# A change to a kernel

A Trainium2 kernel in Tile for eight cores. Each change is traced through the code before it is run; then its result is given, and at the end why.

## The inputs

From the reference program:

~~~python
kernel_name = 'mk_conv_preact_d1_conv_nchw384_9683d1'
_drawn_inputs = setup_float32
def setup_float32(seed: int = 0):
    np.random.seed(seed)
    _w = jnp.asarray
    def _rec_inputs():
        import jax
        import jax.numpy as jnp
        _gk = jax.random.key(0)
        x = -0.0002221 + 1 * jax.random.normal(jax.random.fold_in(_gk, 1), (16, 384, 64, 64), jnp.float32)
        return x
    x = _rec_inputs()
    def _L0_conv_setup():
        import jax, jax.numpy as jnp
        import numpy as np
        DIM = 384
        HEAD_DIM = 32
        NUM_HEADS = DIM // HEAD_DIM
        DOWN = 2
        EPS = 1e-12
        def conv1x1(x, w, b):
            y = jnp.einsum('oc,bchw->bohw', w, x)
            if b is not None:
                y = y + b[None, :, None, None]
            return y
        key = jax.random.key(0)
        ks = jax.random.split(key, 7)
        s = 1.0 / np.sqrt(DIM)
        x = jax.random.normal(ks[0], (16, DIM, 64, 64), dtype=jnp.float32)
        qk_w = jax.random.normal(ks[1], (2 * DIM, DIM), dtype=jnp.float32) * s
        qk_b = jax.random.normal(ks[2], (2 * DIM,), dtype=jnp.float32) * 0.02
        v_w = jax.random.normal(ks[3], (DIM, DIM), dtype=jnp.float32) * s
        v_b = jax.random.normal(ks[4], (DIM,), dtype=jnp.float32) * 0.02
        proj_w = jax.random.normal(ks[5], (DIM, DIM), dtype=jnp.float32) * s
        proj_b = jax.random.normal(ks[6], (DIM,), dtype=jnp.float32) * 0.02
        temperature = jnp.ones((NUM_HEADS, 1, 1), dtype=jnp.float32)
        return {'x': x, 'qk_w': qk_w, 'qk_b': qk_b, 'v_w': v_w, 'v_b': v_b, 'proj_w': proj_w, 'proj_b': proj_b, 'temperature': temperature}
    _L0_conv_all = _L0_conv_setup()
    _L0_conv_in = {k: v for k, v in _L0_conv_all.items() if k in ('qk_w', 'qk_b', 'v_w', 'v_b', 'proj_w', 'proj_b', 'temperature', )}
    del _L0_conv_all
    return {
        "x": x,
        "L0_conv_qk_w": _L0_conv_in["qk_w"],
        "L0_conv_qk_b": _L0_conv_in["qk_b"],
        "L0_conv_v_w": _L0_conv_in["v_w"],
        "L0_conv_v_b": _L0_conv_in["v_b"],
        "L0_conv_proj_w": _L0_conv_in["proj_w"],
        "L0_conv_proj_b": _L0_conv_in["proj_b"],
        "L0_conv_temperature": _L0_conv_in["temperature"],
    }
def setup_float32(seed=0):
    import zlib
    import numpy as np
    out = dict(_drawn_inputs(seed))
    spreads = {'L0_conv_temperature': (1.0, 0.6)}
    factors = {'L0_conv_qk_w': 36.521, 'L0_conv_qk_b': 64.0, 'L0_conv_v_b': 22.959}
    for name, (base, spread) in spreads.items():
        noise = np.random.default_rng([zlib.crc32(name.encode()), seed]).standard_normal(out[name].shape)
        drawn = base * np.exp(spread * noise) if base else spread * noise
        out[name] = jnp.asarray(drawn.astype(out[name].dtype))
    for name, factor in factors.items():
        out[name] = (out[name] * factor).astype(out[name].dtype)
    return out
def setup_inputs():
    return {k: jnp.asarray(v).astype(jnp.bfloat16) for k, v in setup_float32(0).items()}
~~~

## The kernel

This version passes the check below. Parts that the changes do not touch are left out, as marked.

~~~python
from concourse import bass, mybir
from concourse.libnrt import ArmIdentity, PhysicalAddress
from concourse.replica_groups import get_dma_mask_from_physical
BF = mybir.dt.bfloat16
F32 = mybir.dt.float32
ALU = mybir.AluOpType
AF = mybir.ActivationFunctionType
AX = mybir.AxisListType
ET = mybir.EngineType
C = 384
KC = 3
UPX = 1024
NU = 4
NB = 2
NPIX = 4096
NDS = 1024
FLOOR = (1e-12 / 32.0) ** 2
def input_shard_spec():
    return {"x": (("core_a", "core_b", "hbm"), None, None, None)}
def _arm_table():
    table = {}
    for k in range(512):
        arm = ArmIdentity(k, n=512)
        table[(arm.node_id_4, arm.logical)] = arm.pa
    return table
def kernel(tc, ins, outs):
# ... lines 27 to 42 left out
    ):
        recv = [
            [rp.tile([128, 2, KC, 512], BF, name=f"recv_{s}_{j}") for j in range(2)]
            for s in range(1, 8)
        ]
        def ps(name, tag, shape=(128, 512), dt=F32):
            return psp.tile(list(shape), dt, name=name, tag=tag, bufs=1)
# ... lines 50 to 53 left out
        ) as cc:
# ... lines 55 to 57 left out
            first_tile = pp.tile([128, 2, KC, 256], BF, name="x_first")
            for b in range(NB):
# ... lines 60 to 62 left out
                for j, n in enumerate(cuts):
# ... lines 64 to 66 left out
                    else:
                        t = pp.tile([128, n // h, KC, h], BF, name=f"x_{b}_{j}")[:]
# ... lines 69 to 71 left out
            def halves(b):
                out_ = []
                for t, px, n in pieces[b]:
                    h = min(n, 512)
                    out_ += [(t[:, j], px + j * h, h) for j in range(n // h)]
                return out_
            wqk = pp.tile([128, 6, C], BF, name="wqk")
            wv = pp.tile([128, KC, C], BF, name="wv")
            pw = pp.tile([128, KC, C], BF, name="pw")
            bcol = pp.tile([128, 2 * KC], BF, name="bcol")
            vbc = pp.tile([128, KC], BF, name="vbc")
            pbc = pp.tile([128, KC], BF, name="pbc")
            tcol = pp.tile([128, KC], BF, name="tcol")
            def load_x(b):
                for ap, px, n in sorted(halves(b), key=lambda h: (h[2] == 256, h[1])):
                    nc.sync.dma_start(out=ap, in_=xv[b][:, :, px : px + n])
# ... lines 88 to 101 left out
            ident = pp.tile([128, 128], BF, name="ident")
            indt = pp.tile([128, KC, 32], F32, name="indt")
            indTt = pp.tile([128, C], BF, name="indTt")
            gst = [pp.tile([128, 2, 2], BF, name=f"gs{b}") for b in range(NB)]
            first_y = pp.tile([128, 2, KC, 256], BF, name="y_first")
            ones = pp.tile([128, 512], BF, name="ones")
            negs = pp.tile([128, 128], BF, name="negs")
            xT = pp.tile([128, 2 * NU, 400], BF, name="xT")
            adiag = pp.tile([128, KC, 128], BF, name="adiag")
            wqkT = [pp.tile([128, KC, C], BF, name=f"ws{q}") for q in range(2)]
            T01 = [pp.tile([128, KC, 2, 9], F32, name=f"T{b}") for b in range(NB)]
            tkd = pp.tile([128, KC, 128], BF, name="tkd")
            tk2 = pp.tile([128, KC, 128], BF, name="tk2")
            tqr = pp.tile([128, 128], BF, name="tqr")
            tcm = pp.tile([128, KC + 1, KC], BF, name="tcm")
            tq2 = pp.tile([128, 128], BF, name="tq2")
            pTs = pp.tile([128, KC, C], BF, name="pTs")
            mask = pp.tile([128, 4, 32], F32, name="mask")
            indb = pp.tile([128, 32], BF, name="indb")
            onesf = pp.tile([128, 1], F32, name="onesf")
# ... lines 122 to 139 left out
            tcs = pp.tile([128, KC], F32, name="tcs")
            def make_indicators():
                nc.gpsimd.memset(indt[:], 1.0 / (12 * NPIX))
                nc.gpsimd.affine_select(
                    out=indt[:], in_=indt[:], compare_op=ALU.is_ge, fill=0.0,
                    base=0, pattern=[[128, KC], [-12, 32]], channel_multiplier=1,
                )
                nc.gpsimd.affine_select(
                    out=indt[:], in_=indt[:], compare_op=ALU.is_ge, fill=0.0,
                    base=11, pattern=[[-128, KC], [12, 32]], channel_multiplier=-1,
                )
                nc.gpsimd.tensor_scalar(indb[:], indt[:, 2, :], 12.0 * NPIX, None, ALU.mult)
            pbf = pp.tile([128, KC], F32, name="pbf")
            def make_indicators_t():
                nc.gpsimd.memset(indTt[:], 1.0)
                nc.gpsimd.affine_select(
                    out=indTt[:], in_=indTt[:], compare_op=ALU.is_ge, fill=0.0,
                    base=0, pattern=[[1, C]], channel_multiplier=-12,
                )
                nc.gpsimd.affine_select(
                    out=indTt[:], in_=indTt[:], compare_op=ALU.is_ge, fill=0.0,
                    base=11, pattern=[[-1, C]], channel_multiplier=12,
                )
            def warm(n, tag, cols=512):
                t = ps("warm", tag)
                for _ in range(n):
                    nc.tensor.matmul(
                        t[:, 0:cols], lhsT=ones[:, 0:128], rhs=ones[:, 0:cols], start=True, stop=True
                    )
            def copy(eng, out_, in_):
                if eng is nc.scalar:
                    nc.scalar.copy(out_, in_)
                else:
                    eng.tensor_copy(out_, in_)
            def batch(b):
                first = b == 0
                sml = nc.gpsimd if first else nc.vector
                V = nc.vector
                T = T01[b]
# ... lines 179 to 182 left out
                G = [ps(f"G{k}", f"A{k}") for k in range(KC)]
                srow = ps("srow", "C0")
                rows = [
                    wp.tile([128, KC, 256], BF, name=f"rows{i}", tag="rows", bufs=3)
# ... lines 187 to 192 left out
                def square(i, k, piece=None):
# ... lines 194 to 196 left out
                    junk = wp.tile([128, 512], BF, name=tag, tag=tag, bufs=2 if on_pool else 1)
                    for j, (ap, off, n) in enumerate(spans[proc[i]]):
# ... lines 199 to 205 left out
                        elif on_act:
                            nc.scalar.activation(dst, src, AF.Square, accum_out=acc)
                        else:
                            V.scalar_tensor_tensor(
                                out=dst, in0=src, scalar=1.0, in1=src,
                                op0=ALU.mult, op1=ALU.mult, accum_out=acc,
                            )
                def square_sum(i):
                    for j in range(2 if i == last else 4):
                        nc.tensor.matmul(
                            sqp[:, 0:32], lhsT=sqs[i][:, j * 128 : j * 128 + 128], rhs=indb[:],
                            start=(i == 0 and j == 0), stop=(i == last and j == 1), skip_group_check=True,
                        )
                def row_add(i):
                    for j, (ap, off, n) in enumerate(spans[proc[i]]):
                        rv = ap.rearrange("p k (r a w) -> p k r a w", a=2, w=64)
                        for k in range(KC):
# ... lines 223 to 225 left out
                            if i < last:
                                V.tensor_tensor(dst, rv[:, k, :, 0], rv[:, k, :, 1], ALU.add)
                            else:
                                V.scalar_tensor_tensor(
                                    out=dst, in0=rv[:, k, :, 0], scalar=1.0, in1=rv[:, k, :, 1],
                                    op0=ALU.mult, op1=ALU.add, accum_out=T[:, k, 0, 1 + j : 2 + j],
                                )
                def transp(i):
                    tp = tps[i] = ps(f"tp{i}", f"B{i % 2}")
                    for k in range(KC):
                        v = rows[i][:, k, :].rearrange("p (w e) -> p e w", e=2)
                        for j in range(2):
                            nc.tensor.matmul(
                                tp[:, k * 128 : (k + 1) * 128], lhsT=v[:, j], rhs=ident[:],
                                start=(j == 0), stop=(j == 1),
                            )
                def gram(i):
                    st, sp = i == 0, i >= 2 * NU - 2
                    skip = i == 2 * NU - 1
                    for k in range(KC):
                        nc.tensor.matmul(
                            G[k][:, k * 128 : C], lhsT=xT[:, i, k * 128 : (k + 1) * 128],
                            rhs=xT[:, i, k * 128 : C], start=st, stop=sp, skip_group_check=skip,
                        )
                        nc.tensor.matmul(
                            sqp[:, 32 + k : 33 + k], lhsT=xT[:, i, k * 128 : (k + 1) * 128],
                            rhs=xT[:, i, C : C + 1],
                            start=(st and k == 0 and not first), stop=(sp and k == KC - 1),
                            skip_group_check=True,
                        )
                    if not skip:
                        row_sums(i)
                def row_sums(i):
                    nc.tensor.matmul(
                        srow[:, 0:C], lhsT=negs[:], rhs=xT[:, i, 0:C], start=(i == 0), stop=(i == last)
                    )
                wT = [None] * KC
                def w_transpose(k, os=range(6)):
                    if wT[k] is None:
                        wT[k] = ps(f"wT{k}", ("B0", "B1", "D0")[k], (128, 2 * C), BF)
                    for o in os:
                        nc.tensor.transpose(
                            wT[k][:, o * 128 : (o + 1) * 128], wqk[:, o, k * 128 : (k + 1) * 128], ident[:]
                        )
                for i in range(2 * NU):
                    row_add(i)
                    transp(i)
                    if i == last:
                        for j in range(len(spans[proc[i]])):
                            for k in range(KC):
                                square(i, k, j)
                            if j == 0:
                                copy(nc.scalar, xT[:, i - 1, 0:C], tps[i - 1][:, 0:C])
                    else:
                        for k in range(KC):
                            square(i, k)
                        if i > 0:
                            copy(V, xT[:, i - 1, 0:C], tps[i - 1][:, 0:C])
                    if i > 0:
                        if first:
                            square_sum(i - 1)
                            if i == last:
                                square_sum(last)
                        gram(i - 1)
                if first:
                    make_indicators_t()
                    nc.gpsimd.tensor_scalar(tcs[:], tcol[:], float(2**30), None, ALU.mult)
                    nc.gpsimd.tensor_copy(pbf[:], pbc[:])
                copy(V, xT[:, last, 0:C], tps[last][:, 0:C])
                V.tensor_copy(T[:, :, 0, 0], sqp[:, 32:35])
                if first:
                    sqc = wp.tile([128, 32], F32, name="sqc", tag="sqc", bufs=1)
                    V.tensor_copy(sqc[:], sqp[:, 0:32])
                row_sums(last)
                gp = ps("gp", "D0")
                for k in range(KC):
                    nc.tensor.matmul(
# ... lines 303 to 305 left out
                    )
                if first:
                    nc.tensor.matmul(
                        gp[0:32, 17:18], lhsT=sqc[:], rhs=onesf[:], start=False, stop=True,
                        skip_group_check=True,
                    )
                gram(last)
                w_transpose(0)
                w_transpose(1)
                srow_sb = wp.tile([128, C], F32, name="srow_sb", tag="srow_sb")
                nc.scalar.copy(srow_sb[:], srow[:, 0:C])
                gs = wp.tile([32, 4], F32, name="gs", tag="gs", bufs=2)
                V.tensor_reduce(gs[:, 0:2], gp[0:32, 0:18].rearrange("p (a b) -> p a b", a=2), AX.X, ALU.add)
# ... lines 319 to 324 left out
                sc = wp.tile([128, KC], F32, name="sc", tag="sc", bufs=2)
# ... lines 326 to 330 left out
                wraw = wp.tile([128, C], BF, name="wraw", tag="wraw", bufs=1)
                nc.scalar.copy(wraw[:], wT[0][:, C : 2 * C])
                Gc = wp.tile([128, KC, C], BF, name="Gc", tag="Gc", bufs=1)
                def centre(k):
                    V.scalar_tensor_tensor(
                        out=Gc[:, k, k * 128 : C], in0=srow_sb[:, k * 128 : C], scalar=sc[:, k : k + 1],
                        in1=G[k][:, k * 128 : C], op0=ALU.mult, op1=ALU.add,
                    )
                centre(0)
                bp = ps("bp", "D1")
                for k in range(KC):
                    nc.tensor.matmul(
                        bp[:, 4 * k : 4 * k + 4], lhsT=indTt[:, k * 128 : (k + 1) * 128],
                        rhs=gst[b][:].rearrange("p a b -> p (a b)"),
                        start=True, stop=True,
                    )
                w_transpose(2)
                low = ps("low", "C0", (128, 2 * C), BF)
                if first:
                    for e in range(KC):
                        nc.tensor.transpose(
                            low[:, C + e * 128 : C + (e + 1) * 128], wv[:, e, 256:384], ident[:]
                        )
                nc.tensor.transpose(low[:, 0:128], Gc[:, 0, 128:256], ident[:])
                nc.tensor.transpose(low[:, 128:256], Gc[:, 0, 256:384], ident[:])
                mr = wp.tile([128, KC, 2], F32, name="mr", tag="mr", bufs=2)
                V.tensor_reduce(
# ... lines 358 to 361 left out
                def w_scale(eng, part, k):
                    src = wraw[:] if (part, k) == (1, 0) else wT[k][:, part * C : (part + 1) * C]
                    if eng is nc.scalar:
                        nc.scalar.activation(ws[part][:, k, :], src, AF.Copy, scale=mr[:, k, 1:2])
                    else:
                        V.tensor_scalar(ws[part][:, k, :], src, mr[:, k, 1:2], None, ALU.mult)
                uf = wp.tile([128, KC], F32, name="uf", tag="uf", bufs=2)
                ub = wp.tile([128, KC], BF, name="ub", tag="ub", bufs=2)
                sml.tensor_scalar(uf[:], sc[:], 1.0 / NPIX, None, ALU.mult)
                nm = wp.tile([128, KC, 2], BF, name="nm", tag="nm", bufs=2)
                nf = wp.tile([128, KC], F32, name="nf", tag="nf", bufs=2)
                sml.tensor_scalar(nf[:], mr[:, :, 0], -1.0, None, ALU.mult)
                sml.tensor_copy(nm[:, :, 0], nf[:])
                sml.tensor_tensor(nm[:, :, 1], nf[:], nm[:, :, 0], ALU.subtract)
                H = [wp.tile([128, KC, C], BF, name=f"H{p}", tag=f"H{p}", bufs=1) for p in range(2)]
                E = [wp.tile([128, KC, C], BF, name=f"E{p}", tag=f"E{p}", bufs=1) for p in range(2)]
                hp = [None, None]
                def h_one(part, k, c):
                    nc.tensor.matmul(
                        hp[part][c][:, 0:C], lhsT=Gc[:, k, c * 128 : (c + 1) * 128],
                        rhs=ws[part][:, k, :], start=(k == 0), stop=(k == KC - 1),
                    )
                def h0_col(c):
                    for k in range(c + 1):
                        nc.tensor.matmul(
                            hp[0][c][:, 0:C], lhsT=Gh[:, c, :] if k == c else Gc[:, k, c * 128 : (c + 1) * 128],
                            rhs=ws[0][:, k, :], start=(k == 0), stop=(k == c),
                        )
                def h_evac(part, c, eng):
                    if eng is nc.scalar:
                        nc.scalar.activation(H[part][:, c, :], hp[part][c][:, 0:C], AF.Copy, scale=(2 - part) / 16384)
                    else:
                        V.tensor_scalar(H[part][:, c, :], hp[part][c][:, 0:C], 1.0 / 16384, None, ALU.mult)
                def e_mul(part, c):
                    V.tensor_tensor(E[part][:, c, :], H[part][:, c, :], ws[part][:, c, :], ALU.mult)
# ... lines 397 to 399 left out
                w_scale(nc.scalar, 1, 1)
                nc.scalar.copy(Gc[:, 1, 0:128], low[:, 0:128])
                w_scale(nc.scalar, 1, 2)
                hp[1] = [ps(f"H1{c}", ("A0", "D1", "A1")[c]) for c in range(KC)]
                def h_row(part, k, cs=range(KC)):
                    for c in cs:
                        h_one(part, k, c)
                h_row(1, 0)
                nc.tensor.transpose(low[:, 256:384], Gc[:, 1, 256:384], ident[:])
                nc.scalar.copy(Gc[:, 2, 0:256], low[:, 128:384])
                V.tensor_tensor(ub[:], uf[:], mr[:, :, 0], ALU.subtract)
                w_scale(V, 0, 1)
                w_scale(V, 0, 2)
                w_scale(V, 0, 0)
                if first:
                    wvs = wp.tile([128, KC, C], BF, name="wvs", tag="wvs", bufs=1)
                    def v_scale(eng, c, src):
                        if eng is nc.scalar:
                            nc.scalar.activation(wvs[:, c, :], src, AF.Copy, scale=mr[:, c, 1:2])
                        else:
                            V.tensor_scalar(wvs[:, c, :], src, mr[:, c, 1:2], None, ALU.mult)
                    v_scale(nc.scalar, 2, low[:, C : 2 * C])
                h_row(1, 1)
                h_row(1, 2)
                tp = ps("tcol", "C0")
                for j in (3, 4, 5, 0, 1, 2):
                    part, d = divmod(j, KC)
                    for k in range(KC):
# ... lines 428 to 430 left out
                        )
                tcf = tcm[:].rearrange("p a b -> p (a b)")
                V.tensor_tensor(tcf[:, 0 : KC * (KC + 1) : KC + 1][:, 0:KC], tp[:, KC : 2 * KC], bcol[:, KC : 2 * KC], ALU.add)
                V.tensor_tensor(tcm[:, KC, :], tp[:, 0:KC], bcol[:, 0:KC], ALU.add)
                for c in range(KC):
                    h_evac(1, c, nc.scalar)
                    e_mul(1, c)
                hp[0] = [ps(f"H0{c}", ("B0", "B1", "D0")[c]) for c in range(KC)]
                Gh = wp.tile([128, KC, 128], BF, name="Gh", tag="Gh", bufs=1)
                for k in range(KC):
                    sml.tensor_scalar(Gh[:, k, :], Gc[:, k, k * 128 : (k + 1) * 128], 0.5, None, ALU.mult)
                h0_col(0)
                h0_col(1)
                trk, trq = ps("trk", "A0"), ps("trq", "A2")
                for d in range(KC):
                    nc.tensor.matmul(
                        trk[0:KC, d * 128 : (d + 1) * 128], lhsT=tcm[:, d, :], rhs=ident[:], start=True, stop=True
                    )
                nc.tensor.matmul(trq[0:KC, 0:128], lhsT=tcm[:, KC, :], rhs=ident[:], start=True, stop=True)
                h0_col(2)
                h_evac(0, 0, nc.scalar)
                e_mul(0, 0)
                h_evac(0, 1, nc.scalar)
                e_mul(0, 1)
                nc.scalar.copy(tkd[0:KC].rearrange("p d c -> p (d c)"), trk[0:KC, 0:C])
                nc.scalar.copy(tqr[0:KC, :], trq[0:KC, 0:128])
                sml.tensor_tensor(tq2[0:KC, :], tqr[0:KC, :], tqr[0:KC, :], ALU.mult)
                nc.scalar.activation(tk2[0:KC].rearrange("p d c -> p (d c)"), trk[0:KC, 0:C], AF.Square)
                V.scalar_tensor_tensor(
                    out=E[0][:, 2, :], in0=hp[0][2][:, 0:C], scalar=2.0 / 16384, in1=ws[0][:, 2, :],
                    op0=ALU.mult, op1=ALU.mult,
                )
                if first:
                    vfirst = wp.tile([128, KC, 2, 256], BF, name="vfirst", tag="vfirst", bufs=1)
                    vp = [[None] * KC, [None] * KC]
                    def v_mm(q, e):
                        vp[q][e] = ps(f"v{q}{e}", (("A0", "A1", "A2"), ("B0", "B1", "D0"))[q][e])
                        for c in range(KC):
                            nc.tensor.matmul(
                                vp[q][e][:, 0:256], lhsT=wvs[:, c, e * 128 : (e + 1) * 128],
                                rhs=first_tile[:, q, c, :], start=(c == 0), stop=(c == KC - 1),
                            )
                nn = ps("nn", "C0")
                t2k = tk2[:].rearrange("p d (g e) -> p d g e", g=4)
                for k in range(KC):
                    ev = E[1][:, k, :].rearrange("p (d g e) -> p d g e", d=KC, g=4)
                    for g in range(4):
                        nc.tensor.matmul(
                            nn[32 * g : 32 * g + 32, 0:96], lhsT=ones[:, 0:32], rhs=ev[:, :, g],
                            start=(k == 0), stop=False, skip_group_check=True,
                        )
                S = ps("S", "D1")
                for g in range(4):
                    gsl = slice(32 * g, 32 * g + 32)
                    for d in range(KC):
                        hs = slice(d * 128 + 32 * g, d * 128 + 32 * g + 32)
                        for k in range(KC):
                            nc.tensor.matmul(
                                S[gsl, 32 * d : 32 * d + 32], lhsT=ws[0][:, k, hs],
                                rhs=H[1][:, k, hs], start=(k == 0), stop=False,
                            )
                        nc.tensor.matmul(
                            S[gsl, 32 * d : 32 * d + 32], lhsT=tqr[:, gsl],
                            rhs=tkd[:, d, gsl], start=False, stop=True,
                        )
                for g in range(4):
                    nc.tensor.matmul(
                        nn[32 * g : 32 * g + 32, 0:96], lhsT=ones[:, 0:32], rhs=t2k[:, :, g],
                        start=False, stop=True, skip_group_check=True,
                    )
                if first:
                    wvp = ps("wvT", "A1", (128, 2 * C), BF)
                    for c in range(2):
                        for e in range(KC):
                            lo = c * C + e * 128
                            nc.tensor.transpose(
                                wvp[:, lo : lo + 128], wv[:, e, c * 128 : (c + 1) * 128], ident[:]
                            )
                    v_scale(nc.scalar, 0, wvp[:, 0:C])
                    v_scale(V, 1, wvp[:, C : 2 * C])
                nq = ps("nq", "B0")
                for d in range(KC):
                    for k in range(KC):
                        nc.tensor.matmul(
                            nq[:, d : d + 1], lhsT=E[0][:, k, d * 128 : (d + 1) * 128],
                            rhs=ones[:, 0:1], start=(k == 0), stop=False,
                        )
                    nc.tensor.matmul(
                        nq[:, d : d + 1], lhsT=tq2[:],
                        rhs=ident[:, d : d + 1], start=False, stop=True,
                    )
                if first:
                    pT0 = ps("pT0", "D0", (128, C), BF)
                    pT12 = ps("pT12", "B1", (128, 2 * C), BF)
                    for k in (1, 2, 0):
                        dst = pT12 if k else pT0
                        for o in range(KC):
                            lo = (k // 2) * C + o * 128
                            nc.tensor.transpose(
                                dst[:, lo : lo + 128], pw[:, o, k * 128 : (k + 1) * 128], ident[:]
                            )
                    bvp = ps("bvp", "C0")
                    for e in range(KC):
                        for c in range(KC):
                            nc.tensor.matmul(
                                bvp[:, 2 * e : 2 * e + 2], lhsT=wvs[:, c, e * 128 : (e + 1) * 128],
                                rhs=nm[:, c, :], start=(c == 0), stop=(c == KC - 1),
                            )
                    for q, e in ((0, 0), (0, 1), (0, 2), (1, 0), (1, 1), (1, 2)):
                        v_mm(q, e)
                nrm = wp.tile([128, 99], F32, name="nrm", tag="nrm", bufs=1)
                if first:
                    bv = wp.tile([128, KC], F32, name="bv", tag="bv", bufs=1)
                    def v_bias(j):
                        V.tensor_tensor(
                            bv[:], vbc[:] if j == 0 else bv[:],
                            bvp[:, 0:6].rearrange("p (e j) -> p e j", j=2)[:, :, j], ALU.add,
                        )
                    def v_evac(q, e):
                        nc.scalar.activation(
                            vfirst[:, e, q, :], vp[q][e][:, 0:256], AF.Identity, bias=bv[:, e : e + 1]
                        )
                def bc(t):
                    return t[:].unsqueeze(2).broadcast_to([128, KC, 32])
                L = wp.tile([128, KC, 32], F32, name="L", tag="L", bufs=1)
                def norm_ln(part, lo, hi):
                    V.tensor_scalar(nrm[:, lo:hi], part[:, 0 : hi - lo], FLOOR, None, ALU.max)
                    nc.scalar.activation(nrm[:, lo:hi], nrm[:, lo:hi], AF.Ln, scale=float(2**30))
                norm_ln(nn, 0, 96)
                V.tensor_tensor(L[:], S[:, 0:96].rearrange("p (d e) -> p d e", d=KC), bc(tcs), ALU.mult)
                norm_ln(nq, 96, 99)
                for lo, hi in ((0, 96), (96, 99)):
                    nc.scalar.activation(nrm[:, lo:hi], nrm[:, lo:hi], AF.Exp, scale=-0.5)
                V.tensor_tensor(L[:], L[:], nrm[:, 0:96].rearrange("p (d e) -> p d e", d=KC), ALU.mult)
                V.tensor_tensor(L[:], L[:], nrm[:, 96:99].unsqueeze(2).broadcast_to([128, KC, 32]), ALU.mult)
                mx = wp.tile([128, KC], F32, name="mx", tag="mx", bufs=1)
                if first:
                    v_bias(0)
                V.tensor_reduce(mx[:], L[:], AX.X, ALU.max)
                if first:
                    v_bias(1)
                V.tensor_tensor(L[:], L[:], bc(mx), ALU.subtract)
                if first:
                    V.tensor_copy(pTs[:, 0, :], pT0[:])
                    for k in (1, 2):
                        nc.scalar.copy(pTs[:, k, :], pT12[:, (k - 1) * C : k * C])
                nc.scalar.activation(L[:], L[:], AF.Exp)
                if first:
                    for e in range(KC):
                        v_evac(0, e)
                    v_evac(1, 0)
                sm = wp.tile([128, KC], F32, name="sm", tag="sm", bufs=1)
                V.tensor_reduce(sm[:], L[:], AX.X, ALU.add)
                V.reciprocal(sm[:], sm[:])
                for d in range(KC):
                    V.scalar_tensor_tensor(
                        out=adiag[:, d, :].rearrange("p (g e) -> p g e", g=4),
                        in0=L[:, d : d + 1, :].broadcast_to([128, 4, 32]), scalar=sm[:, d : d + 1],
                        in1=mask[:], op0=ALU.mult, op1=ALU.mult,
                    )
                PA = wp.tile([128, KC, C], BF, name="PA", tag="PA", bufs=1)
                pap = [ps(f"PA{e}", ("C0", "D1", "A0")[e]) for e in range(KC)]
                for e in range(KC):
                    nc.tensor.matmul(pap[e][:, 0:C], lhsT=adiag[:, e, :], rhs=pTs[:, e, :], start=True, stop=True)
                copy(nc.scalar, PA[:, 0, :], pap[0][:, 0:C])
                copy(V, PA[:, 1, :], pap[1][:, 0:C])
                copy(nc.scalar, PA[:, 2, :], pap[2][:, 0:C])
                if first:
                    v_evac(1, 1)
                    v_evac(1, 2)
                if first:
                    for q in range(2):
                        pt = [ps(f"y{q}{o}", (("A1", "A2", "B0"), ("C0", "D1", "B1"))[q][o]) for o in range(KC)]
                        def y_mm(o, e):
                            nc.tensor.matmul(
                                pt[o][:, 0:256], lhsT=PA[:, e, o * 128 : (o + 1) * 128],
                                rhs=vfirst[:, e, q, :], start=(e == 0 and o != 1), stop=(e == KC - 1),
                            )
                        nc.tensor.matmul(
                            pt[1][:, 0:256], lhsT=ident[:], rhs=first_tile[:, q, 1, :], start=True, stop=False,
                        )
                        eo = [(e, o) for e in range(KC) for o in range(KC)]
                        for e, o in eo if q == 0 else sorted(eo, key=lambda t: t[1]):
                            y_mm(o, e)
                        for o in range(KC):
                            if o == 1:
                                nc.scalar.activation(
                                    first_y[:, q, o, :], pt[o][:, 0:256], AF.Identity, bias=pbf[:, o : o + 1]
                                )
                            else:
                                V.scalar_tensor_tensor(
                                    out=first_y[:, q, o, :], in0=pt[o][:, 0:256], scalar=pbf[:, o : o + 1],
                                    in1=first_tile[:, q, o, :], op0=ALU.add, op1=ALU.add,
                                )
                weff = wp.tile([128, KC, C], BF, name="weff", tag="weff", bufs=1)
                wep = [ps(f"We{c}", ("A0", "A1", "A2")[c]) for c in range(KC)]
                for c in range(KC):
                    for e in range(KC):
                        nc.tensor.matmul(
                            wep[c][:, 0:C], lhsT=wv[:, e, c * 128 : (c + 1) * 128], rhs=PA[:, e, :],
                            start=(e == 0), stop=(e == KC - 1),
                        )
                def w_evac(eng, c, lo, hi):
                    if eng is nc.scalar:
                        nc.scalar.activation(weff[:, c, lo:hi], wep[c][:, lo:hi], AF.Copy, scale=mr[:, c, 1:2])
                    else:
                        V.tensor_scalar(weff[:, c, lo:hi], wep[c][:, lo:hi], mr[:, c, 1:2], None, ALU.mult)
                w_evac(V, 0, 0, C)
                w_evac(nc.scalar, 1, 0, C)
                w_evac(V, 2, 0, C)
                bps = ps("bps", "D0")
                for o in range(KC):
                    osl = slice(o * 128, (o + 1) * 128)
# ... lines 644 to 648 left out
                for o in range(KC):
                    for c in range(KC):
                        nc.tensor.matmul(
                            bps[:, 4 + 2 * o : 6 + 2 * o], lhsT=weff[:, c, o * 128 : (o + 1) * 128],
                            rhs=nm[:, c, :], start=(c == 0), stop=(c == KC - 1),
                        )
                bo = wp.tile([128, KC], F32, name="bo", tag="bo", bufs=2)
# ... lines 656 to 660 left out
                for j, (ap, px, n) in enumerate(hv):
                    if n == 256:
                        continue
                    tags = (("B0", "B1", "D0"), ("A0", "A1", "A2"))[j % 2]
                    pt = [ps(f"o{o}", tags[o]) for o in range(KC)]
                    for c in range(KC):
                        for o in range(KC):
                            nc.tensor.matmul(
                                pt[o][:, 0:n], lhsT=weff[:, c, o * 128 : (o + 1) * 128],
                                rhs=ap[:, c, :], start=(c == 0), stop=(c == KC - 1),
                            )
                    for o in range(KC):
                        V.scalar_tensor_tensor(
                            out=ap[:, o, :], in0=pt[o][:, 0:n], scalar=bo[:, o : o + 1],
                            in1=ap[:, o, :], op0=ALU.add, op1=ALU.add,
                        )
            with tc.manual_schedule(engines={ET.PE, ET.Activation, ET.DVE, ET.Pool}):
                warm(6, "D1")
                make_indicators()
                batch(0)
                batch(1)
            rounds = [
                (b, first_y[:, px // 256 : px // 256 + 1] if n == 256 else t, px, n)
                for b in range(NB) for t, px, n in pieces[b]
            ]
            nr = len(rounds)
            def parts(k, r):
                return KC if rounds[k][3] == 256 and r == 1 else 1
            with tc.manual_schedule(engines={ET.SP, ET.Pool}):
                for arm in tc.SwitchCoreId([ET.Pool, ET.SP]):
                    r = arm.logical % 8
                    base = arm.logical - r
                    if r == 0:
                        cc.wait_entry_barrier(synchronizes=[t[:] for q in recv for t in q])
                        def store(i, px, n, src, o=slice(0, KC)):
                            h = min(n, 512)
                            for j in range(n // h):
                                lo = px + j * h
                                nc.sync.dma_start(out=ov[i][:, o, lo : lo + h], in_=src[:, j, o])
                        def own(k, o=slice(0, KC)):
                            b, t, px, n = rounds[k]
                            store(b, px, n, t, o)
                        def landing(s, k):
                            n = rounds[k][3]
                            h = min(n, 512)
                            flat = recv[s - 1][k % 2][:].rearrange("p h k w -> p (h k w)")
                            return flat[:, 0 : KC * n].rearrange("p (h k w) -> p h k w", k=KC, w=h)
# ... lines 708 to 710 left out
                        def give_credit():
                            k, s = pending.pop(0)
                            peer = phys[(arm.node_id_4, base + s)]
                            mask = get_dma_mask_from_physical(arm.pa.phys, peer.phys)
                            cc.remote_sem_update(
                                credit[k % 2], pid=peer.pnc, routing_id=peer.rid,
                                dma_engine_mask=mask & -mask, release=[recv[s - 1][k % 2][:]],
                            )
# ... lines 719 to 733 left out
                        while pending:
                            give_credit()
                    else:
                        root = phys[(arm.node_id_4, base)]
                        mask = get_dma_mask_from_physical(arm.pa.phys, root.phys)
                        for k, (b, t, px, n) in enumerate(rounds):
                            if k >= 2:
                                cc.wait_inc(credit[k % 2], 1, acquire=[], block_collective=True)
                            dst = recv[r - 1][k % 2][:].rearrange("p h k w -> p (h k w)")
                            src = t.rearrange("p h k w -> p (h k w)")
                            step = KC * n // parts(k, r)
                            for lo in range(0, KC * n, step):
                                cc.remote_dma(
                                    dst[:, lo : lo + step], src[:, lo : lo + step],
                                    remote_sem=arrive[r - 1][k % 2],
                                    pid=root.pnc, routing_id=root.rid, dma_engine_mask=mask,
                                )
~~~

## The check

Each version is built for the chip and then run in the instruction-level simulator with its race detector on. The run must end, and the outputs must be finite and agree with the reference within bounds. A version can fail by a data race, a semaphore race, a deadlock, NaN or inf, wrong values, a read of memory that it has not written, or a refusal by the build. The simulator fills memory that was never written with NaN and refuses most reads of bytes that still belong to an earlier tile. Tile gives a tile its slot at its first write; tiles of one tag take their slots in the order in which the code first writes them, while other ready work may be reordered; a deadlock over slots is found when the kernel is built. The race detector takes semaphore waits and drains, with what follows from them, as order. Queue order serves between TensorE's matmuls and transposes, except in the row-tile case below; on another engine it does not order a compute instruction's write after an earlier compute instruction's read, whatever the distance. It also counts as data races, when nothing orders them, two engines on one PSUM bank and 32-partition quadrant, reads included; two matmuls from different row tiles of one tiling mode into one bank and quadrant; and two Pool instructions in which different Q7 cores both read or both write the same 16 partitions, the cores being counted from each operand's start partition. A wait on an engine's compute instruction covers its earlier compute instructions. Most reads of SBUF or PSUM bytes last written under another tensor's name are refused, padding included.

## Change 1, to the kernel above

~~~diff
--- before.py
+++ after.py
@@ -441,34 +441,43 @@
                     sml.tensor_scalar(Gh[:, k, :], Gc[:, k, k * 128 : (k + 1) * 128], 0.5, None, ALU.mult)
                 h0_col(0)
                 h0_col(1)
-                trk, trq = ps("trk", "A0"), ps("trq", "A2")
+                h0_col(2)
+                trk, trq = ps("trk", "A0"), ps("trq", "D1")
+                nc.tensor.matmul(trq[0:KC, 0:128], lhsT=tcm[:, KC, :], rhs=ident[:], start=True, stop=True)
                 for d in range(KC):
                     nc.tensor.matmul(
                         trk[0:KC, d * 128 : (d + 1) * 128], lhsT=tcm[:, d, :], rhs=ident[:], start=True, stop=True
                     )
-                nc.tensor.matmul(trq[0:KC, 0:128], lhsT=tcm[:, KC, :], rhs=ident[:], start=True, stop=True)
-                h0_col(2)
+                if first:
+                    wvp = [ps(f"wvT{c}", ("A1", "A2")[c], (128, C), BF) for c in range(2)]
+                    for c in (1, 0):
+                        for e in range(KC):
+                            nc.tensor.transpose(
+                                wvp[c][:, e * 128 : (e + 1) * 128], wv[:, e, c * 128 : (c + 1) * 128], ident[:]
+                            )
                 h_evac(0, 0, nc.scalar)
                 e_mul(0, 0)
                 h_evac(0, 1, nc.scalar)
                 e_mul(0, 1)
-                nc.scalar.copy(tkd[0:KC].rearrange("p d c -> p (d c)"), trk[0:KC, 0:C])
                 nc.scalar.copy(tqr[0:KC, :], trq[0:KC, 0:128])
                 sml.tensor_tensor(tq2[0:KC, :], tqr[0:KC, :], tqr[0:KC, :], ALU.mult)
                 nc.scalar.activation(tk2[0:KC].rearrange("p d c -> p (d c)"), trk[0:KC, 0:C], AF.Square)
+                nc.scalar.copy(tkd[0:KC].rearrange("p d c -> p (d c)"), trk[0:KC, 0:C])
                 V.scalar_tensor_tensor(
                     out=E[0][:, 2, :], in0=hp[0][2][:, 0:C], scalar=2.0 / 16384, in1=ws[0][:, 2, :],
                     op0=ALU.mult, op1=ALU.mult,
                 )
                 if first:
+                    v_scale(V, 1, wvp[1][:])
+                if first:
                     vfirst = wp.tile([128, KC, 2, 256], BF, name="vfirst", tag="vfirst", bufs=1)
                     vp = [[None] * KC, [None] * KC]
                     def v_mm(q, e):
                         vp[q][e] = ps(f"v{q}{e}", (("A0", "A1", "A2"), ("B0", "B1", "D0"))[q][e])
-                        for c in range(KC):
+                        for c in (2, 1, 0):
                             nc.tensor.matmul(
                                 vp[q][e][:, 0:256], lhsT=wvs[:, c, e * 128 : (e + 1) * 128],
-                                rhs=first_tile[:, q, c, :], start=(c == 0), stop=(c == KC - 1),
+                                rhs=first_tile[:, q, c, :], start=(c == 2), stop=(c == 0),
                             )
                 nn = ps("nn", "C0")
                 t2k = tk2[:].rearrange("p d (g e) -> p d g e", g=4)
@@ -479,6 +488,22 @@
                             nn[32 * g : 32 * g + 32, 0:96], lhsT=ones[:, 0:32], rhs=ev[:, :, g],
                             start=(k == 0), stop=False, skip_group_check=True,
                         )
+                for g in range(4):
+                    nc.tensor.matmul(
+                        nn[32 * g : 32 * g + 32, 0:96], lhsT=ones[:, 0:32], rhs=t2k[:, :, g],
+                        start=False, stop=True, skip_group_check=True,
+                    )
+                nq = ps("nq", "B0")
+                for d in range(KC):
+                    for k in range(KC):
+                        nc.tensor.matmul(
+                            nq[:, d : d + 1], lhsT=E[0][:, k, d * 128 : (d + 1) * 128],
+                            rhs=ones[:, 0:1], start=(k == 0), stop=False,
+                        )
+                    nc.tensor.matmul(
+                        nq[:, d : d + 1], lhsT=tq2[:],
+                        rhs=ident[:, d : d + 1], start=False, stop=True,
+                    )
                 S = ps("S", "D1")
                 for g in range(4):
                     gsl = slice(32 * g, 32 * g + 32)
@@ -493,32 +518,6 @@
                             S[gsl, 32 * d : 32 * d + 32], lhsT=tqr[:, gsl],
                             rhs=tkd[:, d, gsl], start=False, stop=True,
                         )
-                for g in range(4):
-                    nc.tensor.matmul(
-                        nn[32 * g : 32 * g + 32, 0:96], lhsT=ones[:, 0:32], rhs=t2k[:, :, g],
-                        start=False, stop=True, skip_group_check=True,
-                    )
-                if first:
-                    wvp = ps("wvT", "A1", (128, 2 * C), BF)
-                    for c in range(2):
-                        for e in range(KC):
-                            lo = c * C + e * 128
-                            nc.tensor.transpose(
-                                wvp[:, lo : lo + 128], wv[:, e, c * 128 : (c + 1) * 128], ident[:]
-                            )
-                    v_scale(nc.scalar, 0, wvp[:, 0:C])
-                    v_scale(V, 1, wvp[:, C : 2 * C])
-                nq = ps("nq", "B0")
-                for d in range(KC):
-                    for k in range(KC):
-                        nc.tensor.matmul(
-                            nq[:, d : d + 1], lhsT=E[0][:, k, d * 128 : (d + 1) * 128],
-                            rhs=ones[:, 0:1], start=(k == 0), stop=False,
-                        )
-                    nc.tensor.matmul(
-                        nq[:, d : d + 1], lhsT=tq2[:],
-                        rhs=ident[:, d : d + 1], start=False, stop=True,
-                    )
                 if first:
                     pT0 = ps("pT0", "D0", (128, C), BF)
                     pT12 = ps("pT12", "B1", (128, 2 * C), BF)
@@ -529,15 +528,6 @@
                             nc.tensor.transpose(
                                 dst[:, lo : lo + 128], pw[:, o, k * 128 : (k + 1) * 128], ident[:]
                             )
-                    bvp = ps("bvp", "C0")
-                    for e in range(KC):
-                        for c in range(KC):
-                            nc.tensor.matmul(
-                                bvp[:, 2 * e : 2 * e + 2], lhsT=wvs[:, c, e * 128 : (e + 1) * 128],
-                                rhs=nm[:, c, :], start=(c == 0), stop=(c == KC - 1),
-                            )
-                    for q, e in ((0, 0), (0, 1), (0, 2), (1, 0), (1, 1), (1, 2)):
-                        v_mm(q, e)
                 nrm = wp.tile([128, 99], F32, name="nrm", tag="nrm", bufs=1)
                 if first:
                     bv = wp.tile([128, KC], F32, name="bv", tag="bv", bufs=1)
@@ -557,10 +547,21 @@
                     V.tensor_scalar(nrm[:, lo:hi], part[:, 0 : hi - lo], FLOOR, None, ALU.max)
                     nc.scalar.activation(nrm[:, lo:hi], nrm[:, lo:hi], AF.Ln, scale=float(2**30))
                 norm_ln(nn, 0, 96)
+                norm_ln(nq, 96, 99)
                 V.tensor_tensor(L[:], S[:, 0:96].rearrange("p (d e) -> p d e", d=KC), bc(tcs), ALU.mult)
-                norm_ln(nq, 96, 99)
                 for lo, hi in ((0, 96), (96, 99)):
                     nc.scalar.activation(nrm[:, lo:hi], nrm[:, lo:hi], AF.Exp, scale=-0.5)
+                if first:
+                    v_scale(nc.scalar, 0, wvp[0][:])
+                    bvp = ps("bvp", "C0")
+                    for e in range(KC):
+                        for c in range(KC):
+                            nc.tensor.matmul(
+                                bvp[:, 2 * e : 2 * e + 2], lhsT=wvs[:, c, e * 128 : (e + 1) * 128],
+                                rhs=nm[:, c, :], start=(c == 0), stop=(c == KC - 1),
+                            )
+                    for q, e in ((0, 0), (0, 1), (0, 2), (1, 0)):
+                        v_mm(q, e)
                 V.tensor_tensor(L[:], L[:], nrm[:, 0:96].rearrange("p (d e) -> p d e", d=KC), ALU.mult)
                 V.tensor_tensor(L[:], L[:], nrm[:, 96:99].unsqueeze(2).broadcast_to([128, KC, 32]), ALU.mult)
                 mx = wp.tile([128, KC], F32, name="mx", tag="mx", bufs=1)
@@ -578,7 +579,6 @@
                 if first:
                     for e in range(KC):
                         v_evac(0, e)
-                    v_evac(1, 0)
                 sm = wp.tile([128, KC], F32, name="sm", tag="sm", bufs=1)
                 V.tensor_reduce(sm[:], L[:], AX.X, ALU.add)
                 V.reciprocal(sm[:], sm[:])
@@ -596,11 +596,12 @@
                 copy(V, PA[:, 1, :], pap[1][:, 0:C])
                 copy(nc.scalar, PA[:, 2, :], pap[2][:, 0:C])
                 if first:
+                    v_mm(1, 1)
+                    v_evac(1, 0)
                     v_evac(1, 1)
-                    v_evac(1, 2)
                 if first:
                     for q in range(2):
-                        pt = [ps(f"y{q}{o}", (("A1", "A2", "B0"), ("C0", "D1", "B1"))[q][o]) for o in range(KC)]
+                        pt = [ps(f"y{q}{o}", (("A1", "A2", "C0"), ("D1", "B0", "A0"))[q][o]) for o in range(KC)]
                         def y_mm(o, e):
                             nc.tensor.matmul(
                                 pt[o][:, 0:256], lhsT=PA[:, e, o * 128 : (o + 1) * 128],
@@ -609,8 +610,11 @@
                         nc.tensor.matmul(
                             pt[1][:, 0:256], lhsT=ident[:], rhs=first_tile[:, q, 1, :], start=True, stop=False,
                         )
+                        if q == 1:
+                            v_mm(1, 2)
+                            v_evac(1, 2)
                         eo = [(e, o) for e in range(KC) for o in range(KC)]
-                        for e, o in eo if q == 0 else sorted(eo, key=lambda t: t[1]):
+                        for e, o in eo:
                             y_mm(o, e)
                         for o in range(KC):
                             if o == 1:
@@ -623,7 +627,7 @@
                                     in1=first_tile[:, q, o, :], op0=ALU.add, op1=ALU.add,
                                 )
                 weff = wp.tile([128, KC, C], BF, name="weff", tag="weff", bufs=1)
-                wep = [ps(f"We{c}", ("A0", "A1", "A2")[c]) for c in range(KC)]
+                wep = [ps(f"We{c}", ("A1", "A2", "C0")[c]) for c in range(KC)]
                 for c in range(KC):
                     for e in range(KC):
                         nc.tensor.matmul(
~~~

### Trace

1. Diff in order.
- `h0_col(2)` moves ahead of trk/trq. trq moves from tag A2 to D1 and its matmul goes first. wvp becomes two [128, 384] BF tiles, A1 and A2, transposed here for c = 1, 0.
- The tkd copy goes after the tk2 Square.
- `v_scale(V, 1, wvp[1][:])` follows the E[0] write; `v_mm` runs c = 2, 1, 0 with flags to match.
- The t2k matmuls of nn (C0) and all of nq (B0) come before S (D1). The old copies and the old wvp are removed.
- bvp (C0) and the v_mm calls leave their old place. norm_ln(nq) precedes the L product. After the nrm Exp come `v_scale(nc.scalar, 0, ...)`, bvp, v00, v01, v02 and v10.
- `v_evac(1, 0)` moves after PA. v11 is computed there, and v12 inside q = 1.
- y tags become (A1, A2, C0) and (D1, B0, A0); the q = 1 order becomes e outer. wep tags become (A1, A2, C0).

2. `h0_col(2)` writes hp[0][2] in D0. The previous D0 tile is wT2, last read by `w_scale(V, 0, 2)`, earlier in the code. Its operands are Gh[:, 2], Gc[:, 0 and 1, 256:384] and ws[0], all emitted before it. PE only waits for Gh earlier than it did, and the Gh writers need nothing from trk or trq. No cycle.

3. Is D1 free for trq? Its previous tile is H11, read only by `h_evac(1, 1, nc.scalar)`, which precedes. trq's reader is the tqr copy, and S in D1 is first written after that copy in the code. The S group needs tqr anyway. trk in A0 follows H10, read by `h_evac(1, 0)`. Each trk and trq region is written before its read: rows 0:3, columns 0:384 and 0:128. Closed by those lines.

4. wvp[0] in A1 follows H12, read by `h_evac(1, 2)`. wvp[1] in A2 follows G2; its centring read lies in lines left out or near them, but Gc[:, 2] is already used by `h_row(1, 2)` and Gh. Each tile is 768 bytes, inside one 2 KiB bank. Transposes e = 0, 1, 2 fill columns 0:128, 128:256 and 256:384, so the full-tile reads by v_scale touch only written data. Unit step, even length and aligned starts satisfy the rule in the Trainium skill's PSUM page for 2-byte transposes. The output dtype equals the input dtype. The identity operand is the one already in use.

5. Are wvs and wvp defined in time? wvs and `v_scale` come from the earlier `if first` block, with c = 2 done from `low`. c = 1 is written by V after E[0][:, 2], c = 0 by Activation after the Exp. bvp and the v_mm calls come after both. `v_bias` closes over bvp, which is now bound after the def, but `v_bias(0)` is called later still. The Python names resolve.

6. nn: for k = 0 each g starts its own quadrant, k = 1, 2 add, and t2k adds with stop. No other start lands in C0 in between. tk2 is produced before. nq in B0 follows H00, read by `h_evac(0, 0)`. Column d starts, adds k = 1, 2, adds the tq2 term, then column d+1 starts. The start of column 1 clears the bank's bits, but column 0 is complete and its data stay. S keeps the same pattern per (g, d). The results are unchanged.

7. Swapping tk2 and tkd changes only which copy waits. Both read trk on one engine, and their readers on PE are emitted later. norm_ln(nq) before the L product writes nrm[96:99]; nn's part is columns 0:96. The Exp reads follow each Ln.

8. Could the later scalar `v_scale` lock PE and Activation? PE before bvp: nn, nq, S, pT0 (D0, after hp[0][2] is read by V), pT12 (B1, after `h_evac(0, 1)`). None needs wvs. Activation reaches v_scale after Ln and Exp, which need V on nn and nq, which need PE matmuls already ahead. bvp then takes C0 (nn read by norm_ln), v00 takes A0 (trk read twice on Activation), v01 takes A1 (wvp[0] read by the scale), v02 takes A2 (wvp[1] read by V), and v10 takes B0 (nq read). V's `v_bias(0)` waits for bvp, whose inputs lie behind it. Activation's L Exp waits for V's subtraction, after `v_bias(1)`. No edge points forward.

9. v_mm with c = 2, 1, 0: start at 2, stop at 0, one group of columns 0:256. Correct, with only the sum order altered.

10. pap: C0 needs bvp released (`v_bias(1)`), D1 needs S (the L product), A0 needs v00 (`v_evac(0, 0)`). All precede. v11 in B1 needs pT12 released by the two scalar copies into pTs, which precede. v10 stays in B0 until `v_evac(1, 0)`, with no other B0 tile in between.

11. y, q = 0: A1 after `v_evac(0, 1)`, A2 after `v_evac(0, 2)`, C0 after the PA[:, 0] copy. The y matmuls read vfirst[:, e, 0], evacuated for e = 0..2.
q = 1: y11 takes B0 after `v_evac(1, 0)` with the identity matmul, start=True. v12 then takes D0 after pT0, read by V's `tensor_copy`. `v_evac(1, 2)` is emitted before any q = 1 y_mm, so vfirst[:, 2, 1] is written before `y_mm(o, 2)`. v12's start is in D0 and leaves B0's bits alone, so y11's unstarted e = 0 adds onto x as intended. y10 takes D1 after the PA[:, 1] copy, y12 takes A0 after the PA[:, 2] copy.

12. Does `v_evac(1, 2)` behind q = 0's activation of y01 on Activation cause a cycle? That activation needs q = 0's PE matmuls, which are ahead of v12 on PE. PE after v12 waits on `v_evac(1, 2)` only from e = 2. No cycle.

13. e outer, o inner for q = 1 interleaves three groups in three different banks, D1, B0 and A0. Each o sees e = 0, 1, 2 with start at e = 0 (o = 1 started by ident). Fine.

14. wep takes A1, A2, C0, after y00, y01 and y02, each read by V or Activation above. bps in D0 follows v12, evacuated. Outputs use B0 (y11 read), B1 (v11 evacuated), D0 (bps, whose readers are left out but unchanged), A0 (y12 read), A1 and A2 (wep read by `w_evac`). In batch 1, wep's A1 follows H12, A2 follows G2, C0 follows pap[0]; all are read before. trq in D1 also holds for b = 1, followed by S.

15. Could two engines meet in one bank? wvp was read by both Activation and V in A1; now each reads its own bank. Every successor in a tag waits for the earlier tile's release. Activation's tk2 and tkd share A0 on one engine. Pool instructions keep their operands and order, and SBUF tiles are unchanged in size.

16. Weighing: no step left a failure. The riskiest access is v12 and its evacuation placed between y11's opening matmul and its e = 2 term. It is closed by D0 being distinct from B0 and by `v_evac(1, 2)` being emitted before `for e, o in eo`. The next riskiest, trq in D1, is closed by `h_evac(1, c, nc.scalar)` before and the tqr copy ahead of S. The forecast is that it passes.

Verdict before the run: it passes the check (chance of passing: 92 in 100).

### Result

The version passed the check.

## Why change 1 passed

A near version deadlocked:

~~~text
concourse.bass_interp.DeadlockException: Deadlock detected!
Tile v01_740 (needed by I-741, InstMatmult from kernel.py::478) is waiting for a slot of tag 'A1' of pool 'ps' (bufs=1); all of that tag's slots are held by wvT0_617.
If the tiles on a line above must be live at the same time, raise bufs= for their tag or give some of them another tag.
Core 0, ins I-742, InstMatmult from kernel.py::478 deadlocked waiting for instruction I-741, InstMatmult from kernel.py::478 to start in instruction I-742
Core 0, ins I-743, InstMatmult from kernel.py::478 deadlocked waiting for instruction I-742, InstMatmult from kernel.py::478 to start in instruction I-743
[cut]
~~~

From that version to this one:

~~~diff
--- before.py
+++ after.py
@@ -529,13 +529,4 @@
                                 dst[:, lo : lo + 128], pw[:, o, k * 128 : (k + 1) * 128], ident[:]
                             )
-                    bvp = ps("bvp", "C0")
-                    for e in range(KC):
-                        for c in range(KC):
-                            nc.tensor.matmul(
-                                bvp[:, 2 * e : 2 * e + 2], lhsT=wvs[:, c, e * 128 : (e + 1) * 128],
-                                rhs=nm[:, c, :], start=(c == 0), stop=(c == KC - 1),
-                            )
-                    for q, e in ((0, 0), (0, 1), (0, 2), (1, 0)):
-                        v_mm(q, e)
                 nrm = wp.tile([128, 99], F32, name="nrm", tag="nrm", bufs=1)
                 if first:
@@ -563,4 +554,13 @@
                 if first:
                     v_scale(nc.scalar, 0, wvp[0][:])
+                    bvp = ps("bvp", "C0")
+                    for e in range(KC):
+                        for c in range(KC):
+                            nc.tensor.matmul(
+                                bvp[:, 2 * e : 2 * e + 2], lhsT=wvs[:, c, e * 128 : (e + 1) * 128],
+                                rhs=nm[:, c, :], start=(c == 0), stop=(c == KC - 1),
+                            )
+                    for q, e in ((0, 0), (0, 1), (0, 2), (1, 0)):
+                        v_mm(q, e)
                 V.tensor_tensor(L[:], L[:], nrm[:, 0:96].rearrange("p (d e) -> p d e", d=KC), ALU.mult)
                 V.tensor_tensor(L[:], L[:], nrm[:, 96:99].unsqueeze(2).broadcast_to([128, KC, 32]), ALU.mult)
~~~

The move most likely to break is that of `bvp` and the `v_mm` calls. `v01` takes tag A1, whose only slot (`bufs=1`) holds `wvT0` until its last reader, `v_scale(nc.scalar, 0, wvp[0][:])`, has run. In the passing version that line stands just before `bvp = ps("bvp", "C0")` and the four `v_mm` calls. Activation reaches it after Ln and Exp, which need only PE work already queued (`nn`, `nq`), so A1 comes free before `v01` is due.

The near version has the same line, but `bvp` and the `v_mm` calls stand before `norm_ln(nn, 0, 96)` and so before the scale. The message says `v01_740` waits for A1, held by `wvT0_617`, with I-742 and I-743 queued behind I-741. The tile cannot be released before its last reader, the scale, and that scale writes `wvs[:, 0]`, which `v01` reads ahead of it in the code, so the scale waits for `v01`.

The deciding rule comes from the code and the message: with one slot per tag, the last read of the old tile must not itself wait for the first write of the next or for work behind it; in the near version the scale writes `wvs[:, 0, :]`, which the `bvp` and `v_mm` matmuls emitted before it read, so it waits for them.

The near version also has `bvp` and `v00` read `wvs[:, 0, ...]` before any line writes it; the deadlock hid that (not run). The passing order closes this too, since the same scale writes that part.

On a chip. No chip run of this version is shown, and a pass in the simulator leaves that open.

The trace in hindsight. The forecast was right. Step 8 decided it: "v01 takes A1 (wvp[0] read by the scale)" names the very release whose absence before `v01` stops the near version, and step 5 places both wvs writes ahead of `bvp`. Step 16 names v12 in D0 as the riskiest access; the near run shows that the placement of the A1 release also decides the outcome. Step 4 leans on left-out lines for G2's centring read, and step 14 for the readers of `bps`. The pass settles both doubts for the checker, along with the slot chains of steps 10 to 14 and the q = 1 interleaving of step 13.

To carry over. When work is moved between engine streams under a manual schedule with one-slot PSUM tags, check for each new tile that the last reader of its tag's previous tile is emitted before its first write. Check also that every slice it reads has been written by then.
